# A change to a kernel

A Trainium2 kernel in raw Bass. Each change is traced through the code before it is run; then its result is given, and at the end why.

## The inputs

From the reference program:

~~~python
kernel_name = 'mk_perceiver_d1_seqx_r4_5b818a'
~~~

The reference program's inputs, by name, type and shape:

~~~text
x: float32 [2, 256, 256]
ctx_1024: float32 [2, 4096, 256]
L0_xattn_w_q: float32 [256, 1024]
L0_xattn_w_k: float32 [256, 1024]
L0_xattn_w_v: float32 [256, 1024]
L0_xattn_w_o: float32 [1024, 256]
L0_attn_wq: float32 [256, 256]
L0_attn_wk: float32 [256, 256]
L0_attn_wv: float32 [256, 256]
L0_attn_wo: float32 [256, 256]
L0_ffn_Wg: float32 [256, 8]
L0_ffn_bg: float32 [8]
L0_ffn_W1: float32 [8, 256, 256]
L0_ffn_b1: float32 [8, 256]
L0_ffn_W2: float32 [8, 256, 256]
L0_ffn_b2: float32 [8, 256]
~~~

## The kernel

This version passes the check below. Parts that the changes do not touch are left out, as marked.

~~~python
import math
from contextlib import ExitStack
import concourse.bass as bass
from concourse import mybir
FP32 = mybir.dt.float32
FP16 = mybir.dt.float16
BF16 = mybir.dt.bfloat16
ALU = mybir.AluOpType
ACT = mybir.ActivationFunctionType
AX = mybir.AxisListType
P = 128
B, TQ, TK, D = 2, 256, 4096, 256
# ... lines 13 to 15 left out
XH, XD = 16, 64
HP = XH // 2
STEPS = HP * B
SLOTS = TK // P
KCH = TK // 512
CS = 512 // P
WS = 16.0
XSCALE = XD ** -0.5 / WS
MS = 256.0
SH, SD = 16, 16
E, F = 8, 256
EPS = 1e-5
ES = 256.0
IQ = 12
DV = 7
TC = 9
# ... lines 32 to 41 stand in the diff
K_AT = {s: j for s, p in enumerate(PARTS) for w, j, half in p if w == "k" and half}
V_AT = {s: j for s, p in enumerate(PARTS) for w, j, half in p if w == "v" and half}
# ... lines 44 to 58 stand in the diff
XN_BANK, GATE_BANK = 2, 3
AVERAGE_AT = (24, 27)
PLACE_BANKS = ((0, 1), (4, 5))
ROWS_AHEAD = 3
LN_AT, ROOT_AT, XT_AT = 13, 15, 18
SPLIT_K_AT, SPLIT_V_AT = 16, 12
NU = 2 * KCH
NP = 8
# ... lines 67 to 72 stand in the diff
    def sb(name, shape, dt=FP32):
        return stack.enter_context(nc.sbuf_tensor(name, shape, dt))
    def sem(name):
        return stack.enter_context(nc.semaphore(name))
    with stack:
        ps = stack.enter_context(nc.psum_tensor("ps", [P, 8, 512], FP32))
        ctx_hi = sb("ctx_hi", [P, B, NC, TK], FP16)
        ctx_lo = sb("ctx_lo", [P, B, NC, TK], FP16)
        k1 = sb("k1", [P, B, 2, TK], FP16)
        k2 = sb("k2", [P, B, 2, TK], FP16)
        q1 = sb("q1", [P, B, 2, TQ], FP16)
        q2 = sb("q2", [P, B, 2, TQ], FP16)
# ... lines 85 to 91 stand in the diff
        o_norm = sb("o_norm", [P, TQ])
        x_sb = sb("x_sb", [P, NT, D])
        xn = sb("xn", [P, NT, D])
        xnT = sb("xnT", [P, NC, T])
        wqk_raw = sb("wqk_raw", [P, B, 2, NC, P])
        wk_hi = sb("wk_hi", [P, B, NC, P], FP16)
        wk_lo = sb("wk_lo", [P, B, NC, P], FP16)
        wv_raw = sb("wv_raw", [P, B, NC, P])
        wv_hi = sb("wv_hi", [P, B, NC, P], FP16)
        wv_lo = sb("wv_lo", [P, B, NC, P], FP16)
        wo_raw = sb("wo_raw", [P, B, D])
        m_part = sb("m_part", [P, KCH, 2, 2])
# ... lines 104 to 115 left out
        p_hi = probs[:, NX:NP, :, :].rearrange("p n h q -> p (n h q)").bitcast(FP16) \
            .rearrange("p (n h q) -> p n h q", n=NP, h=2)
        p_lo = psums[:, :, :, :, :].rearrange("p b k h q -> p (b k h q)").bitcast(FP16) \
            .rearrange("p (n h q) -> p n h q", n=NP, h=2)
# ... lines 120 to 172 left out
        b2_sb = o_raw[0:E, :]
# ... lines 174 to 181 left out
        s_ln = sem("s_ln")
# ... lines 183 to 186 left out
        s_th = sem("s_th")
        s_tl = [sem("s_tl0"), sem("s_tl1")]
# ... lines 189 to 199 left out
        s_qh = sem("s_qh")
        s_kh = sem("s_kh")
        s_vc = sem("s_vc")
        s_mr = sem("s_mr")
        s_exp = sem("s_exp")
        s_ql = sem("s_ql")
        s_kl = sem("s_kl")
        s_red = sem("s_red")
        s_mn = sem("s_mn")
        s_mz = sem("s_mz")
        s_hi = sem("s_hi")
        s_lo = sem("s_lo")
# ... lines 212 to 218 stand in the diff
        s_yx = sem("s_yx")
        s_ya = sem("s_ya")
        s_aw = sem("s_aw")
        s_ew = sem("s_ew")
        s_eh = sem("s_eh")
        s_el = sem("s_el")
        s_xl = sem("s_xl")
        s_hh = sem("s_hh")
        s_hl = sem("s_hl")
        s_small = sem("s_small")
        s_out = sem("s_out")
# ... lines 230 to 239 left out
        s_qx = sem("s_qx")
        s_lx = sem("s_lx")
# ... lines 242 to 267 left out
        def at_least(eng, semaphore, count):
            if not (isinstance(count, int) and count <= 0):
                eng.wait_ge(semaphore, count)
        def context_pair(u):
            j, b = divmod(u, 2)
            return b, j // 2, j % 2, slice(512 * j, 512 * (j + 1))
        def slot_of(hp, b, s):
            return hp * (B * SLOTS) + (b * SLOTS + s)
        def step_of(hp, b):
            return hp * B + b
        def load_count(n, par, each):
            return (n - par) * (each // 2) + each
        def split_by_dve(n, s):
            return n * len(DVE_HI) + DVE_HI.index(s) + 1
        def first_step(hp, b):
            return isinstance(hp, int) and hp == 0 and b == 0
        def prepares(hp, b):
            return not (isinstance(hp, int) and hp == HP - 1 and b == B - 1)
        def row_bank(i, b):
            return (4, 5, PM)[(8 * b + i) % 3]
        def attn_units():
            return [(((b * 4 + g) * 2 + kt) * 2 + jj, b * 4 + g, b, g, kt, jj) for b in range(B)
                    for g in range(4) for kt in range(2) for jj in range(2)]
        def tail_sp(sp):
            sp.dma_start(gw_sb[:, :, :], gw.rearrange("(c p) e -> p c e", p=P)).then_inc(s_small, 16)
            sp.dma_start(gb_sb[:, :], gb.rearrange("(a e) -> a e", a=1)).then_inc(s_small, 16)
            sp.wait_ge(s_v, (STEPS - 1) * KCH)
            for i, w in enumerate((aq, ak, av, ao)):
                sp.dma_start(a_raw[:, i, :, :], w.rearrange("(t p) n -> p t n", p=P)).then_inc(s_aw, 16)
            sp.wait_ge(s_sc, (STEPS - 1) * SLOTS)
            for raw, w in ((w2_raw, w2), (w1_raw, w1)):
                sp.dma_start(raw.rearrange("p (m n) -> p m n", n=F),
                             w.rearrange("e (c p) n -> p (e c) n", p=P)).then_inc(s_ew, 16)
            sp.wait_ge(s_yx, STEPS)
# ... lines 302 to 308 left out
        def tail_constants(pool):
# ... lines 310 to 315 left out
            for base, step, mult in ((0, -32, 1), (15, 32, -1)):
                done += 1
                pool.wait_ge(s_tc, done)
                nc.gpsimd.affine_select(out=head_rows[:, :], in_=head_rows[:, :],
                                        compare_op=ALU.is_ge, fill=0.0, base=base,
                                        pattern=[[step, 4]], channel_multiplier=mult) \
# ... lines 322 to 325 left out
            nc.gpsimd.tensor_copy(gather[:, 112:128].rearrange("p (j r) -> p j r", r=4),
                                  head_rows[:, :].unsqueeze(2).to_broadcast([P, 4, 4]))
# ... lines 328 to 334 left out
        def zero_rows(pool):
            pool.wait_ge(s_v, (STEPS - 1) * KCH)
# ... lines 337 to 340 left out
        def tail_pool(pool):
            pool.wait_ge(s_pv, STEPS * SLOTS)
# ... lines 343 to 355 left out
            for gg in range(8):
# ... lines 357 to 361 left out
                nc.gpsimd.tensor_tensor(
# ... lines 363 to 365 left out
                    ALU.add).then_inc(s_ra, 1)
# ... lines 367 to 370 left out
        def turn_weights(pe, w):
            if w == 0:
                pe.wait_ge(s_aw, 4 * 16)
                pe.wait_ge(s_red, STEPS * NU)
                pe.wait_ge(s_ya, STEPS - 1)
# ... lines 376 to 384 left out
        def take_turned(act, w):
            act.wait_ge(s_at, w + 1)
            if w < 2:
                if w == 0:
                    act.wait_ge(s_vone, 1)
                nc.scalar.activation(
                    aqk_T[:, w, :, :, 0:SD].rearrange("p c h d -> p (c h) d"),
                    ps[:, TURN_BANK[w], :].rearrange("p (h d) -> p h d", d=SD),
                    ACT.Copy, scale=(1.0, -2.0)[w]).then_inc(s_ac, 1)
            else:
                if w == 2:
                    act.wait_ge(s_v, STEPS * KCH)
                nc.scalar.activation(avo_T[:, w - 2, :, :].rearrange("p c n -> p (c n)"),
                                     ps[:, TURN_BANK[w], :], ACT.Copy).then_inc(s_ac, 1)
        def transposes_batch(pe, b):
# ... lines 400 to 402 left out
            for c in range(NC):
                for t in range(2):
                    mm = pe.transpose(ps[:, TURN_X[b], (2 * c + t) * P:(2 * c + t + 1) * P],
                                      xn[:, 2 * b + t, c * P:(c + 1) * P], ident[:, :])
            mm.then_inc(s_xt, 1)
        def take_batch(act, b):
            act.wait_ge(s_xt, NC + b + 1)
            nc.scalar.activation(xnT[:, :, b * TQ:(b + 1) * TQ],
                                 ps[:, TURN_X[b], :].rearrange("p (c t) -> p c t", c=NC), ACT.Copy) \
                .then_inc(s_xc, 1)
        def tail_pe(pe, turn_last, last_output):
            def turn(b, bank):
# ... lines 415 to 419 left out
            def turn_output(b):
                pe.wait_ge(s_on2, b + 1)
                turn(b, OUT_BANKS[b][0])
            def project_output(b):
                pe.wait_ge(s_xc, NC + B + b + 1)
                for t in (2 * b, 2 * b + 1):
                    cols = slice(t % 2 * D, (t % 2 + 1) * D)
# ... lines 427 to 430 left out
            def turn_normalised(b):
# ... lines 432 to 434 left out
                turn(b, XN_BANK)
# ... lines 436 to 451 left out
            def qk(i, b):
                w, g = divmod(i, 4)
                n = 8 * b + i
                if n == 2:
                    pe.wait_ge(s_ya, STEPS)
# ... lines 457 to 464 left out
            def lengths(i, b):
                w = i // 4
                pe.wait_ge(s_sq, 8 * b + i + 1)
                pe.matmul(ps[:, row_bank(i, b), 0:TQ], sel[:, w, :], square[:, i % 2, 0:TQ],
                          start=False, stop=True, skip_group_check=True).then_inc(s_nm, 1)
# ... lines 470 to 478 left out
            def place_rows(b):
# ... lines 480 to 484 left out
                for g in range(4):
                    for w in range(2):
                        if g >= 1:
                            pe.wait_ge((s_pq, s_pk)[w], 4 * b + g)
                        rows = slice(64 * w, 64 * w + 64)
                        for i in range(3):
                            mm = pe.matmul(ps[:, PLACE_BANKS[b][w], 0:TQ], place[rows, w, i, g, :],
                                           inv_p[rows, i, b * TQ:(b + 1) * TQ],
# ... lines 493 to 502 left out
            pe.wait_ge(s_or, STEPS)
# ... lines 504 to 510 left out
            def distances(m, b, g, kt, jj):
# ... lines 512 to 516 left out
                keys = slice((2 * b + kt) * P, (2 * b + kt + 1) * P)
                queries = slice(b * TQ, (b + 1) * TQ)
                for j in (2 * jj, 2 * jj + 1):
                    rows = slice(32 * j, 32 * j + 32)
                    for i, (k_part, q_part) in enumerate(((0, 0), (0, 1), (1, 0))):
                        pe.matmul(ps[:, j, 0:TQ], qkx[rows, 1, k_part, g, keys],
                                  qkx[rows, 0, q_part, g, queries], start=(i == 0), stop=(i == 2))
                    mm = pe.matmul(ps[:, j, TQ:2 * TQ], rk[rows, g, keys], rq[rows, g, queries],
# ... lines 525 to 557 left out
            turn_output(0)
# ... lines 559 to 565 left out
            turn_output(1)
# ... lines 567 to 624 left out
        def expert_quarter(k):
            raw, parts = ((w2_raw, w2_p), (w1_raw, w1_p))[k // 4]
            experts = slice(k % 4 * (E // 4), (k % 4 + 1) * (E // 4))
            return [raw[:, k % 4 * 1024:(k % 4 + 1) * 1024]] + \
                [parts[:, i, experts, :, :].rearrange("p e c n -> p (e c n)") for i in range(2)]
        def split_experts_high(act, k):
            if k == 0:
                act.wait_ge(s_ew, 32)
                act.wait_ge(s_v, (STEPS - 1) * KCH)
            if k == 4:
                act.wait_ge(s_v, STEPS * KCH)
            raw, high, _ = expert_quarter(k)
            nc.scalar.activation(high, raw, ACT.Copy, scale=ES).then_inc(s_eh, 1)
        def split_experts_low(dve, k):
            dve.wait_ge(s_eh, k + 1)
            raw, high, low = expert_quarter(k)
            nc.vector.scalar_tensor_tensor(low, raw, ES, high, ALU.mult, ALU.subtract) \
                .then_inc(s_el, 1)
        def tail_act(act, take_turned_output):
            def take_values(b):
                act.wait_ge(s_vp, 2 * b + 2)
                for t in (2 * b, 2 * b + 1):
                    nc.scalar.activation(vx[:, t, :, 0:SD],
                                         ps[:, t, 0:D].rearrange("p (h d) -> p h d", d=SD),
                                         ACT.Copy).then_inc(s_vx, 1)
# ... lines 650 to 656 left out
            def rows(i, b):
                w, g = divmod(i, 4)
                tokens = slice(b * TQ, (b + 1) * TQ)
# ... lines 660 to 662 left out
            def rows_step(i, b):
                if i < 8:
                    squares(i, b)
                if i >= 1:
                    rows(i - 1, b)
            def take_placed(b, g):
                act.wait_ge(s_pl, 8 * b + 2 * g + 1)
                nc.scalar.activation(rq[:, g, b * TQ:(b + 1) * TQ], ps[:, PLACE_BANKS[b][0], 0:TQ],
                                     ACT.Copy).then_inc(s_pq, 1)
# ... lines 672 to 674 left out
            for i in range(9):
                rows_step(i, 0)
                if i == 3:
                    root_of_variance(act, 2, slice(2, NT))
# ... lines 679 to 702 left out
            def take_turned_xn(n, b, bank):
                act.wait_ge(s_xt, NC + B + n)
                nc.scalar.activation(xnT[:, :, b * TQ:(b + 1) * TQ],
                                     ps[:, bank, :].rearrange("p (c t) -> p c t", c=NC), ACT.Copy) \
                    .then_inc(s_xc, 1)
            def take_normalised(b):
                act.wait_ge(s_xt, NC + 2 * B + b + 1)
                nc.scalar.activation(xnT_p[:, 0, :, b * TQ:(b + 1) * TQ],
                                     ps[:, XN_BANK, :].rearrange("p (c t) -> p c t", c=NC), ACT.Copy)
# ... lines 712 to 726 left out
            root_of_variance(act, 3, slice(0, 2))
            take_turned_xn(2, 1, OUT_BANKS[1][0])
            take_normalised(0)
            root_of_variance(act, 4, slice(2, NT))
            act.wait_ge(s_bt, 1)
            nc.scalar.activation(b1_T[:, :], ps[:, 7, 0:E * NC], ACT.Copy).then_inc(s_bc, 1)
# ... lines 733 to 735 left out
            for i in range(E * NC + 1):
# ... lines 737 to 742 left out
                if i == 1:
                    act.wait_ge(s_bt, 2)
                    nc.scalar.activation(best_T[:, :], ps[0:E, 7, :], ACT.Copy, scale=ES) \
                        .then_inc(s_bc, 1)
                    nc.scalar.activation(best_b[:, :], ps[0:E, 7, :], ACT.Copy).then_inc(s_bc, 1)
                if i >= 1:
# ... lines 749 to 751 left out
                    nc.scalar.activation(hid_p[:, (i - 1) % 4, 0, :], hid_m[:, (i - 1) % 2, :],
                                         ACT.Copy).then_inc(s_hh, 1)
        def row_vectors(dve):
# ... lines 755 to 759 left out
            def ones_at(out, columns):
                return nc.vector.tensor_reduce(out, columns, AX.XY if len(columns.shape) > 2 else AX.X,
                                               ALU.add)
# ... lines 763 to 770 left out
            sign, value, first, temp = (rvec[:, i:i + 1] for i in range(6, 10))
            nc.vector.tensor_tensor(first, r0, r1, ALU.add)
            link(nc.vector.tensor_tensor(temp, r2, r3, ALU.add))
            nc.vector.tensor_scalar(value, rk_, 1e6, rq_, ALU.mult, ALU.add).then_inc(s_vec, 1)
            dve.wait_ge(s_vec, 1)
            link(nc.vector.tensor_tensor(value, value, temp, ALU.mult))
            link(nc.vector.tensor_tensor(temp, r2, r3, ALU.subtract))
            link(nc.vector.tensor_tensor(sign, rk_, rq_, ALU.subtract))
            link(nc.vector.tensor_tensor(temp, temp, sign, ALU.mult))
            link(nc.vector.tensor_tensor(sign, r0, r1, ALU.subtract))
            nc.vector.tensor_tensor(sign, sign, temp, ALU.add).then_inc(s_vec, 1)
            assert done[0] == DV
        def tail_dve(dve, variance, normalised):
            def residual(b):
                dve.wait_ge(s_y, b + 1)
                rows = x_sb[:, 2 * b:2 * b + 2, :].rearrange("p t c -> p (t c)")
                nc.vector.tensor_tensor(rows, rows, ps[:, OUT_BANKS[b][1], :], ALU.add) \
                    .then_inc(s_x1, 1)
                dve.wait_ge(s_x1, b + 1)
            def low_xnT(b):
                dve.wait_ge(s_xc, NC + 2 * B + b + 1)
                cols = slice(b * TQ, (b + 1) * TQ)
# ... lines 793 to 795 left out
            def low_rows(i, b):
                w, g = divmod(i, 4)
                tokens = slice(b * TQ, (b + 1) * TQ)
                dve.wait_ge(s_qx, 8 * b + i + 1)
                nc.vector.scalar_tensor_tensor(
                    qkx[:, w, 1, g, tokens], ps[:, row_bank(i, b), 0:TQ], vecs[:, 1 - w:2 - w],
                    qkx[:, w, 0, g, tokens], ALU.add, ALU.subtract).then_inc(s_lx, 1)
            for i in range(3):
                low_rows(i, 0)
            variance(2, slice(2, NT))
            normalised(2, slice(2, NT))
            for i in range(3, 8):
                low_rows(i, 0)
            def inverses(b, k):
                cols = slice(b * TQ, (b + 1) * TQ)
                v, t, tt, ts = inv[:, cols], inv_t[:, cols], nc.vector.tensor_tensor, \
                    nc.vector.tensor_scalar
                if k == 0:
                    dve.wait_ge(s_sl, 8 * (b + 1))
                    i = ts(v, ps[:, 6, cols], -1.0, 1.0, ALU.mult, ALU.add)
                elif k == 1:
                    i = ts(t, v, 0.0, 1e-18, ALU.is_equal, ALU.mult)
                elif k == 2:
                    i = tt(v, v, t, ALU.add)
                elif k == 3:
                    i = nc.vector.reciprocal(v, v)
                elif k == 4:
                    i = ts(v, v, rvec[:, 6:7], 0.0, ALU.mult, ALU.max)
                elif k == 5:
                    i = ts(t, v, 0.0, rvec[:, 7:8], ALU.is_gt, ALU.mult)
                elif k == 6:
                    i = nc.vector.scalar_tensor_tensor(v, v, rvec[:, 8:9], t, ALU.mult, ALU.add)
                elif k % 2 == 1:
# ... lines 829 to 843 left out
            def ratios(m, gg, kt, jj):
# ... lines 845 to 847 left out
                heads = slice(2 * jj, 2 * jj + 2)
# ... lines 849 to 852 left out
                nc.vector.scalar_tensor_tensor(part, ps[:, heads, TQ:2 * TQ], 1e6, part,
                                               ALU.min, ALU.mult).then_inc(s_rt, 1)
# ... lines 855 to 859 left out
            def normalise(b):
                dve.wait_ge(s_ot, 4 * (b + 1))
                o = ps[:, 6:8, :].rearrange("p t (h d) -> p t h d", h=SH)
                for t in range(2):
                    i = nc.vector.reciprocal(orec[:, b, t, :], o[:, t, :, SD])
                i.then_inc(s_dv, 1)
                dve.wait_ge(s_dv, DV + b + 1)
                for t in range(2):
                    i = nc.vector.tensor_tensor(
                        xn[:, 2 * b + t, :].rearrange("p (h d) -> p h d", h=SH), o[:, t, :, 0:SD],
                        orec[:, b, t, :].unsqueeze(2).to_broadcast([P, SH, SD]), ALU.mult)
# ... lines 871 to 888 left out
            variance(3, slice(0, 2))
# ... lines 890 to 892 left out
            normalised(3, slice(0, 2))
            residual(1)
            variance(4, slice(2, NT))
            normalised(4, slice(2, NT))
            low_xnT(0)
            low_xnT(1)
            def per_token(v):
                return v.unsqueeze(2).to_broadcast([P, NT, E])
# ... lines 901 to 907 left out
            nc.vector.tensor_reduce(gs[:, 1, :], ge[:, :, :], AX.X, ALU.add).then_inc(s_g, 1)
            dve.wait_ge(s_g, 3)
            nc.vector.reciprocal(gs[:, 1, :], gs[:, 1, :]).then_inc(s_g, 1)
            dve.wait_ge(s_g, 4)
            nc.vector.tensor_tensor(lg[:, :, :], ge[:, :, :], per_token(gs[:, 1, :]), ALU.mult) \
# ... lines 913 to 920 left out
            nc.vector.tensor_tensor(best[:, :, :], best[:, :, :], rank[:, :, :], ALU.mult) \
# ... lines 922 to 927 left out
            for i in range(E * NC):
# ... lines 929 to 933 left out
                nc.vector.tensor_tensor(hid_m[:, i % 2, :], hid[:, i % 2, :], ps[:, 6 + e % 2, :],
                                        ALU.mult).then_inc(s_hm, 1)
            for t in range(NT):
                dve.wait_ge(s_y, B + E * NC + t)
                nc.vector.scalar_tensor_tensor(x_sb[:, t, :], ps[:, t, 0:D], 1.0 / ES, x_sb[:, t, :],
                                               ALU.mult, ALU.add).then_inc(s_x1, 1)
        block = stack.enter_context(nc.Block())
        @block.sync
        def _(sp):
            wqk_cols = [w.rearrange("(c p) n -> p c n", p=P) for w in (wq, wk)]
            wv_cols = wv.rearrange("(c p) n -> p c n", p=P)
            def load_wqk(par, hp):
                for i, w in enumerate(wqk_cols):
                    sp.dma_start(wqk_raw[:, par, i, :, :], w[:, :, bass.ds(hp * P, P)]) \
# ... lines 948 to 953 left out
            def copy_k2(n, par):
                for half in range(2):
                    sp.wait_ge(s_kh, n * (2 * KCH) + KCH * (half + 1))
                    keys = slice(half * (TK // 2), (half + 1) * (TK // 2))
                    for h in range(2):
                        rows = slice(64 * h, 64 * h + 64)
                        sp.dma_start(k2[rows, par, h, keys], k1[rows, par, h, keys]) \
# ... lines 961 to 975 left out
            def step(hp, b):
# ... lines 977 to 982 left out
                if prepares(hp, b):
                    at_least(sp, s_wvl, n)
                    load_wv(1 - b, hp + b)
                at_least(sp, s_yx, n - 1)
# ... lines 987 to 994 left out
        def _(pe):
            def transposes_x():
                pe.wait_ge(s_ln, LN)
                for c in range(NC):
                    for t in range(NT):
                        mm = pe.transpose(ps[:, MX + c, t * P:(t + 1) * P],
                                          xn[:, t, c * P:(c + 1) * P], ident[:, :])
                    mm.then_inc(s_xt, 1)
            def transposes_ctx(u):
                b, n, half, _ = context_pair(u)
                pe.wait_ge(s_ctx[2 * b + n % 2], 16 * (n // 2 + 1))
                for c in range(NC):
                    if u >= 1:
                        pe.wait_ge((s_tl[0], s_th)[c], (1, 2)[c] * u)
                    for t in range(4):
                        mm = pe.transpose(ps[:, TURNED[c], t * P:(t + 1) * P],
                                          stage[b][:, n % 2, 4 * half + t, c * P:(c + 1) * P],
                                          ident[:, :])
                    mm.then_inc(s_tp, 1)
            def project_q(n, par):
# ... lines 1015 to 1021 stand in the diff
            def project_k(j, n, par, halves=(0, 1)):
                if 0 in halves:
                    at_least(pe, s_kl, n * KCH + j)
                    if j == 0:
                        pe.wait_ge(s_wkl, n + 1)
                keys = slice(512 * j, 512 * (j + 1))
                for c in halves:
                    for i, (w, y) in enumerate(((wk_hi, ctx_hi), (wk_hi, ctx_lo), (wk_lo, ctx_hi))):
                        mm = pe.matmul(ps[:, PK, :], w[:, par, c, :], y[:, par, c, keys],
                                       start=(c == 0 and i == 0), stop=(c == 1 and i == 2))
                if 1 in halves:
                    mm.then_inc(s_k, 1)
            def project_v(j, n, par, halves=(0, 1)):
                if 0 in halves:
                    at_least(pe, s_vl, n * KCH + j)
                    if j == 0:
                        pe.wait_ge(s_wvl, n + 1)
                for t in [2 * half + i for half in halves for i in range(2)]:
                    toks = slice((CS * j + t) * P, (CS * j + t + 1) * P)
                    k = 0
                    for c in range(NC):
                        for y, w in ((ctx_hi, wv_hi), (ctx_hi, wv_lo), (ctx_lo, wv_hi)):
                            mm = pe.matmul(ps[:, PV, t * P:(t + 1) * P], y[:, par, c, toks],
                                           w[:, par, c, :], start=(k == 0), stop=(k == 5))
                            k += 1
                if 1 in halves:
                    mm.then_inc(s_v, 1)
            def maxima(u, n, par):
                j, t = divmod(u, 2)
                bank = MX
                if n == 0:
# ... lines 1053 to 1071 stand in the diff
                                      ident[:, :])
                mm.then_inc(s_tt, 1)
            def project_o(n, par):
                pe.wait_ge(s_te, n + 1)
                pe.wait_ge(s_wo[par], load_count(n, par, 16))
                for t in range(2):
                    mm = pe.matmul(ps[:, PM, t * TQ:(t + 1) * TQ], o_turn[:, t * P:(t + 1) * P],
                                   wo_raw[:, par, :], start=True, stop=True)
                mm.then_inc(s_yx, 1)
            def scores(g, s, n, par):
                at_least(pe, s_exp, g - 1)
                if s == 0:
                    pe.wait_ge(s_mr, n + 1)
                    pe.wait_ge(s_kl, n * KCH + KCH)
                if s % (SLOTS // 2) == 0:
                    pe.wait_ge(s_k2[2 * s // SLOTS], (n + 1) * 32)
                keys = slice(s * P, (s + 1) * P)
                for h in range(2):
                    cols = slice(h * TQ, (h + 1) * TQ)
                    pe.matmul(ps[:, SC + s % 2, cols], k1[:, par, h, keys], q1[:, par, h, :],
                              start=True, stop=False)
                    mm = pe.matmul(ps[:, SC + s % 2, cols], k2[:, par, h, keys], q2[:, par, h, :],
                                   start=False, stop=True)
                mm.then_inc(s_sc, 1)
            def pv(g, s, n):
                pe.wait_ge(s_lo, g + 1)
                if s == 0:
                    at_least(pe, s_or, n)
                if s % CS == 0:
# ... lines 1101 to 1140 stand in the diff
                        pv(slot_of(hp, b, s - LAG), s - LAG, n)
                    elif not first:
                        pv(slot_of(hp, b, s - LAG), SLOTS + s - LAG, n - 1)
                    if s == Q_AT and more:
                        project_q(n + 1, 1 - b)
                    for what, j, half in PARTS[s]:
                        if what == "k" and more:
                            project_k(j, n + 1, 1 - b, (half,))
                        elif what == "v" and j:
                            project_v(j, n, b, (half,))
                        elif what == "v" and more:
                            project_v(0, n + 1, 1 - b, (half,))
                    if s == XT_AT and not more:
                        transposes_batch(pe, 0)
                    if s in TURN_AT and not more:
                        turn_weights(pe, TURN_AT[s])
            pe.wait_ge(s_const, 3)
            for j in range(KCH + 2):
                if j < KCH:
                    transposes_ctx(2 * j)
                if j == 0:
                    transposes_x()
                    pe.wait_ge(s_xc, NC)
# ... lines 1164 to 1169 stand in the diff
                        pe.wait_ge(s_tl[c], 2 * (j - 1) + 1)
                    project_k(j - 1, 0, 0)
                if j >= 2:
                    maxima(2 * (j - 2), 0, 0)
                if j < KCH:
# ... lines 1175 to 1180 stand in the diff
                pe.wait_ge(s_tl[c], 2 * KCH)
            pe.wait_ge(s_red, NU)
            for hp in range(HP):
                step(hp, 0)
                step(hp, 1)
            for s in range(SLOTS - LAG, SLOTS):
                pv((STEPS - 1) * SLOTS + s, s, STEPS - 1)
            tail_pe(pe, lambda: turn_output(STEPS - 1), lambda: project_o(STEPS - 1, 1))
        @block.scalar
        def _(act):
            def split_k(n, par):
                act.wait_ge(s_wqk[par], load_count(n, par, 32))
                at_least(act, s_k, (n - 1) * KCH)
                nc.scalar.activation(wk_hi[:, par, :, :], wqk_raw[:, par, 1, :, :], ACT.Copy,
                                     scale=WS).then_inc(s_wkh, 1)
            def split_v(n, par):
                act.wait_ge(s_wv[par], load_count(n, par, 16))
                at_least(act, s_v, (n - 1) * KCH)
                nc.scalar.activation(wv_hi[:, par, :, :], wv_raw[:, par, :, :], ACT.Copy,
                                     scale=WS).then_inc(s_wvh, 1)
            def take_q(n, par):
                act.wait_ge(s_q, n + 1)
# ... lines 1203 to 1209 stand in the diff
                for h in range(2):
                    rows = slice(64 * h, 64 * h + 64)
                    nc.scalar.activation(k1[rows, par, h, 512 * j:512 * (j + 1)], ps[rows, PK, :],
                                         ACT.Copy).then_inc(s_kh, 1)
            def take_v(j, n):
                act.wait_ge(s_v, n * KCH + j + 1)
                at_least(act, s_pv, n * SLOTS + CS * (j - NV + 1))
                nc.scalar.activation(v_sb[:, j % NV, :, :, XD:2 * XD],
                                     ps[:, PV, :].rearrange("p (t h d) -> p t h d", t=CS, h=2),
                                     ACT.Copy).then_inc(s_vc, 1)
            def take_turned_output(n):
                act.wait_ge(s_tt, n + 1)
                at_least(act, s_yx, n)
                nc.scalar.activation(o_turn[:, :], ps[:, PM, 0:TQ], ACT.Copy).then_inc(s_te, 1)
            def take_max(n, par):
                act.wait_ge(s_mt, n + 1)
                nc.scalar.activation(q2[64:P, par, 0, :], ps[64:P, PM, 0:TQ], ACT.Copy,
                                     scale=1.0 / MS)
                nc.scalar.activation(q2[0:64, par, 1, :], ps[0:64, PM, 0:TQ], ACT.Copy,
                                     scale=1.0 / MS).then_inc(s_mr, 1)
            def context(u):
                b, _, _, keys = context_pair(u)
                for c in range(NC):
                    act.wait_ge(s_tp, 2 * u + c + 1)
                    i = nc.scalar.activation(ctx_hi[:, b, c, keys], ps[:, TURNED[c], :], ACT.Copy)
                    if c == 1:
                        if u >= 4:
                            act.wait_ge(s_tl[1], u - 3)
                        i = nc.scalar.activation(copies[:, u % 4, :], ps[:, TURNED[c], :], ACT.Copy)
                    i.then_inc(s_th, 1)
            def step(hp, b):
                n, more = step_of(hp, b), prepares(hp, b)
                for s in range(SLOTS):
# ... lines 1243 to 1245 left out
                    if s in ACT_HI:
                        at_least(act, s_pv, g - NP + 1)
                        nc.scalar.activation(p_hi[:, s % NP, :, :], scored, ACT.Exp, scale=XSCALE)
                    at_least(act, s_lo, g - NX + 1)
                    nc.scalar.activation(p_raw[:, s % NX, :, :], scored, ACT.Exp, scale=XSCALE) \
                        .then_inc(s_exp, 1)
                    if s == OT_AT and not first_step(hp, b):
                        take_turned_output(n - 1)
                    if s == M_AT and more:
                        take_max(n + 1, 1 - b)
                    if s == Q_AT and more:
                        take_q(n + 1, 1 - b)
                    if s in K_AT and more:
# ... lines 1259 to 1261 left out
                    elif s in V_AT and more:
# ... lines 1263 to 1265 left out
                    if s == SPLIT_V_AT and more:
                        split_v(n + 1, 1 - b)
                    if s == ROOT_AT and not more:
                        root_of_variance(act, 1, slice(0, 2))
                    if s == XT_AT and not more:
                        take_batch(act, 0)
                    if s in TURN_AT and not more:
                        take_turned(act, TURN_AT[s])
                    if s in EXPERTS_AT and not more:
                        split_experts_high(act, EXPERTS_AT.index(s))
            root_of_variance(act, 0, slice(0, NT))
            for j in range(KCH + 1):
                if j < KCH:
                    context(2 * j)
                if j == 0:
                    act.wait_ge(s_xt, NC)
                    for c in range(NC):
                        nc.scalar.activation(xnT[:, c, :], ps[:, MX + c, :], ACT.Copy) \
# ... lines 1284 to 1290 left out
                if j == KCH:
# ... lines 1292 to 1294 left out
                if j < KCH:
# ... lines 1296 to 1300 left out
            tail_act(act, lambda: take_turned_output(STEPS - 1))
        @block.vector
        def _(dve):
# ... lines 1304 to 1306 left out
            def variance(i, tiles):
# ... lines 1308 to 1313 left out
                nc.vector.tensor_scalar(var[:, tiles], mv[:, tiles, 1], EPS, None, ALU.add) \
                    .then_inc(s_ln, 1)
            def normalised(i, tiles):
# ... lines 1317 to 1319 left out
                ln_link(nc.vector.reciprocal(r, r), LN * i + 4)
                ln_link(nc.vector.tensor_tensor(nw, r, r, ALU.mult), LN * i + 5)
                ln_link(nc.vector.tensor_tensor(nw, nw, v, ALU.mult), LN * i + 6)
                ln_link(nc.vector.tensor_scalar(nw, nw, -0.5, 1.5, ALU.mult, ALU.add), LN * i + 7)
                ln_link(nc.vector.tensor_tensor(r, r, nw, ALU.mult), LN * i + 8)
                for t in range(NT)[tiles]:
                    last = nc.vector.tensor_scalar(xn[:, t, :], x_sb[:, t, :], mv[:, t, 0:1],
                                                   rstd[:, t:t + 1], ALU.subtract, ALU.mult)
# ... lines 1328 to 1331 left out
            def low_part(lo, raw, hi):
                return nc.vector.scalar_tensor_tensor(
                    lo.rearrange("p c n -> p (c n)"), raw.rearrange("p c n -> p (c n)"), WS,
                    hi.rearrange("p c n -> p (c n)"), ALU.mult, ALU.subtract)
            def split_k(n, par):
                dve.wait_ge(s_wkh, n + 1)
                low_part(wk_lo[:, par, :, :], wqk_raw[:, par, 1, :, :], wk_hi[:, par, :, :]) \
                    .then_inc(s_wkl, 1)
            def split_v(n, par):
                dve.wait_ge(s_wvh, n + 1)
                low_part(wv_lo[:, par, :, :], wv_raw[:, par, :, :], wv_hi[:, par, :, :]) \
                    .then_inc(s_wvl, 1)
            def take_q(n, par):
# ... lines 1345 to 1351 stand in the diff
                keys = slice(512 * j, 512 * (j + 1))
                for h in range(2):
                    dve.wait_ge(s_kh, n * (2 * KCH) + 2 * j + h + 1)
                    rows, other = slice(64 * h, 64 * h + 64), slice(64 - 64 * h, P - 64 * h)
                    i = nc.vector.tensor_tensor(k1[other, par, h, keys], ps[rows, PK, :],
                                                k1[rows, par, h, keys], ALU.subtract)
                i.then_inc(s_kl, 1)
            def maxima(u, n):
                j, t = divmod(u, 2)
                dve.wait_ge(s_mx, n * NU + u + 1)
                if u == 0:
                    at_least(dve, s_mn, n)
                bank = SC if isinstance(n, int) and n == 0 and t == 1 else MX
                nc.vector.tensor_reduce(m_part[:, j, t, :], ps[:, bank:bank + 2, :], AX.X, ALU.max) \
                    .then_inc(s_red, 1)
            def take_max(n):
                dve.wait_ge(s_red, n * NU + NU)
                at_least(dve, s_mt, n)
                nc.vector.tensor_reduce(m_neg[:, :, 0:P:64], m_part[:, :, :, :].rearrange(
                    "p j t h -> p t h j"), AX.X, ALU.max, negate=True).then_inc(s_mn, 1)
            def context(u):
                b, _, _, keys = context_pair(u)
                dve.wait_ge(s_th, 2 * u + 1)
                nc.vector.tensor_tensor(ctx_lo[:, b, 0, keys], ps[:, TURNED[0], :],
                                        ctx_hi[:, b, 0, keys], ALU.subtract).then_inc(s_tl[0], 1)
            def take_v(j, n):
                dve.wait_ge(s_vc, n * KCH + j + 1)
                chunk = v_sb[:, j % NV, :, :, :]
                nc.vector.tensor_tensor(chunk[:, :, :, 0:XD],
                                        ps[:, PV, :].rearrange("p (t h d) -> p t h d", t=CS, h=2),
                                        chunk[:, :, :, XD:2 * XD], ALU.subtract).then_inc(s_vl, 1)
            def split_p(g, s):
                dve.wait_ge(s_exp, g + 1)
                at_least(dve, s_pv, g - NP + 1)
                nc.vector.tensor_copy(p_hi[:, s % NP, :, :].rearrange("p h q -> p (h q)"),
                                      p_raw[:, s % NX, :, :].rearrange("p h q -> p (h q)")) \
                    .then_inc(s_hi, 1)
# ... lines 1389 to 1410 stand in the diff
                at_least(dve, s_ya, n - 1)
                rows = x_sb[:, 2 * par:2 * par + 2, :].rearrange("p t c -> p (t c)")
                nc.vector.tensor_tensor(rows, rows, ps[:, PM, :], ALU.add).then_inc(s_ya, 1)
            def step(hp, b):
                n, more, first = step_of(hp, b), prepares(hp, b), first_step(hp, b)
                for s in range(SLOTS):
                    if s == OUT_AT and not first:
                        take_output(n - 1, slot_of(hp, b, -1))
                    if s in MAX_AT and more:
                        maxima(MAX_AT[s], n + 1)
                    if s == max(MAX_AT) and more:
# ... lines 1422 to 1424 left out
                    if s == Q_AT and more:
                        take_q(n + 1, 1 - b)
                    if s in K_AT and more:
# ... lines 1428 to 1430 left out
                    elif s in V_AT and more:
                        take_v(0, n + 1)
                    if s == NORM_AT and not first:
                        normalise(n - 1)
                    if s == Y_AT and not first:
# ... lines 1436 to 1438 left out
                    if s == SPLIT_V_AT and more:
                        split_v(n + 1, 1 - b)
                    if s == LN_AT and not more:
                        dve.wait_ge(s_ya, STEPS - 1)
                        layernorm(1, slice(0, 2))
                    if s in EXPERTS_AT and not more:
                        split_experts_low(dve, EXPERTS_AT.index(s))
            dve.wait_ge(s_x, 16)
            layernorm(0, slice(0, NT))
# ... lines 1448 to 1451 left out
            for j in range(KCH + 2):
                if j < KCH:
# ... lines 1454 to 1461 left out
                if j == KCH:
                    take_v(0, 0)
                if 1 <= j <= KCH:
                    take_k(j - 1, 0, 0)
                if j < KCH:
                    context(2 * j + 1)
                if j >= 2:
                    maxima(2 * (j - 2), 0)
                    maxima(2 * (j - 2) + 1, 0)
# ... lines 1471 to 1476 left out
            take_output(STEPS - 1, STEPS * SLOTS - 1)
            normalise(STEPS - 1)
            add_output(STEPS - 1, 1)
            dve.wait_ge(s_ya, STEPS)
            tail_dve(dve, variance, normalised)
        @block.gpsimd
        def _(pool):
            nc.gpsimd.memset(ident[:, :], 0.0).then_inc(s_const, 1)
            nc.gpsimd.memset(v_sb[:, :, :, :, 2 * XD:OW], WS).then_inc(s_const, 1)
# ... lines 1486 to 1494 left out
            for u in range(2 * KCH):
                b, _, _, keys = context_pair(u)
                pool.wait_ge(s_th, 2 * u + 2)
                nc.gpsimd.tensor_tensor(ctx_lo[:, b, 1, keys], copies[:, u % 4, :],
                                        ctx_hi[:, b, 1, keys], ALU.subtract).then_inc(s_tl[1], 1)
            pool.wait_ge(s_tl[1], 2 * KCH)
# ... lines 1501 to 1503 left out
            def step(hp, b):
                n = step_of(hp, b)
                for s in range(SLOTS):
# ... lines 1507 to 1513 left out
                    at_least(pool, s_pv, g - NP + 1)
                    nc.gpsimd.tensor_tensor(p_lo[:, s % NP, :, :].rearrange("p h q -> p (h q)"),
                                            p_raw[:, s % NX, :, :].rearrange("p h q -> p (h q)"),
                                            p_hi[:, s % NP, :, :].rearrange("p h q -> p (h q)"),
# ... lines 1518 to 1525 left out
def kernel(**inputs):
# ... lines 1527 to 1532 left out
    for name in _INS:
        a = _np.ascontiguousarray(inputs[name])
        arrays[f"in_{name}_dram"] = a
        args.append(nc.dram_tensor(f"in_{name}_dram", a.shape, _mybir.dt.from_np(a.dtype),
                                   kind="ExternalInput").ap())
    args.append(nc.dram_tensor("out_0_dram", (B, TQ, D), FP32, kind="ExternalOutput").ap())
# ... lines 1539 to 1541 left out
~~~

## The check

Each version is built for the chip and then run in the instruction-level simulator with its race detector on. The run must end, and the outputs must be finite and agree with the reference within bounds. A version can fail by a data race, a semaphore race, a deadlock, NaN or inf, wrong values, a read of memory that it has not written, or a refusal by the build. The simulator fills memory that was never written with NaN and refuses most reads of bytes that still belong to an earlier tile.

## Change 1, to the kernel above

~~~diff
--- before.py
+++ after.py
@@ -32,10 +32,10 @@
 LN = 9
 SC = 0
 ACC = 2
+PM = 3
 PK = 4
 PV = 5
 MX = 6
-PM = 7
 TURNED = (2, 3)
 PLAN = ("k00", "k01 v10", "v11", "k10", "k11 v20", "v21", "k20", "k21", "v30", "k30 v31", "k31", "v40", "k40", "k41 v41", "v50", "k50", "k51 v51", "v60", "k60", "k61 v61", "k70", "k71", "v70", "v71", "", "", "", "v00", "v01", "", "", "")
 PARTS = [[(w[0], int(w[1]), int(w[2])) for w in p.split()] for p in PLAN]
@@ -44,15 +44,12 @@
 MAX_AT = {4: 0, 6: 1, 8: 2, 10: 3, 11: 4, 13: 5, 14: 6, 16: 7, 17: 8, 19: 9, 20: 10, 22: 11, 23: 12, 25: 13, 26: 14, 28: 15}
 Q_AT, OT_AT, Y_AT, M_AT = 0, 7, 12, 30
 LAG = 3
-MX_USES = {s: [("max", u)] for s, u in MAX_AT.items()}
-MX_USES.setdefault(OT_AT, []).append(("turn", 0))
-MX_USES.setdefault(Y_AT, []).append(("out", 0))
 OUT_AT, NORM_AT = LAG, LAG + 1
 ACT_HI = tuple(s for s in range(TK // P) if s % 4 != 1)
 DVE_HI = tuple(s for s in range(TK // P) if s not in ACT_HI)
 TURN_AT = {20: 0, 23: 1, 27: 2, 29: 3}
 TURN_BANK = (MX, MX + 1, PK, MX)
-TURN_X = (PK, ACC + 1)
+TURN_X = (PK, PM)
 RATIO = (0, 1, 3, 0, 1, 0, 2, 1)
 EXPERTS_AT = (13, 15, 18, 21, 27, 28, 30, 31)
 OUT_BANKS = ((6, 7), (0, 1))
@@ -67,6 +64,7 @@
 NX = 4
 NV = 4
 OW = XD + XD + 2
+AW = XD + 2
 PSHIFT = 6.0 * math.log(2.0) / XSCALE
 def perceiver(nc, x, ctx, wq, wk, wv, wo, aq, ak, av, ao, gw, gb, w1, b1, w2, b2, out):
     stack = ExitStack()
@@ -85,7 +83,7 @@
         v_sb = sb("v_sb", [P, NV, CS, 2, OW], FP16)
         probs = sb("probs", [P, NP, 2, TQ])
         psums = sb("psums", [P, B, 2, 2, TQ])
-        o_acc = sb("o_acc", [P, 2, 2, OW])
+        o_acc = sb("o_acc", [P, 2, 2, AW])
         o_rcp = sb("o_rcp", [P, 2, 2])
         o_raw = sb("o_raw", [P, TQ])
         o_turn = sb("o_turn", [P, TQ])
@@ -212,7 +210,6 @@
         s_vl = sem("s_vl")
         s_or = sem("s_or")
         s_rs = sem("s_rs")
-        s_oa = sem("s_oa")
         s_on = sem("s_on")
         s_tt = sem("s_tt")
         s_te = sem("s_te")
@@ -1015,7 +1012,7 @@
                 at_least(pe, s_mr, n)
                 pe.wait_ge(s_wqk[par], load_count(n, par, 32))
                 for c in range(NC):
-                    mm = pe.matmul(ps[:, PM, 0:TQ], wqk_raw[:, par, 0, c, :],
+                    mm = pe.matmul(ps[:, PM if n else PV, 0:TQ], wqk_raw[:, par, 0, c, :],
                                    xnT[:, c, par * TQ:(par + 1) * TQ],
                                    start=(c == 0), stop=(c == NC - 1))
                 mm.then_inc(s_q, 1)
@@ -1053,19 +1050,25 @@
                     bank = (MX, SC)[u % 2]
                     at_least(pe, s_red, u - 1)
                 pe.wait_ge(s_kh, n * (2 * KCH) + 2 * (j + 1))
-                if n == 0 and u == 0:
-                    pe.wait_ge(s_ql, 1)
+                if u == 0:
+                    pe.wait_ge(s_qh, n + 1)
+                if n:
+                    pe.wait_ge(s_red, n * NU + u)
                 for h in range(2):
                     rows = slice(64 * h, 64 * h + 64)
                     mm = pe.matmul(ps[:, bank + 1 - h, :], q1[rows, par, h, t * P:(t + 1) * P],
                                    k1[rows, par, h, 512 * j:512 * (j + 1)], start=True, stop=True)
                 mm.then_inc(s_mx, 1)
             def max_rows(n):
+                at_least(pe, s_ya, n - 1)
+                pe.wait_ge(s_ql, n + 1)
                 pe.wait_ge(s_mn, n + 1)
                 for t in range(2):
                     mm = pe.transpose(ps[:, PM, t * P:(t + 1) * P], m_neg[:, t, :], ident[:, :])
                 mm.then_inc(s_mt, 1)
             def turn_output(n):
+                if n < STEPS - 2:
+                    pe.wait_ge(s_ql, n + 3)
                 pe.wait_ge(s_on, n + 1)
                 for t in range(2):
                     mm = pe.transpose(ps[:, PM, t * P:(t + 1) * P], o_norm[:, t * P:(t + 1) * P],
@@ -1101,40 +1104,27 @@
                     pe.wait_ge(s_vl, n * KCH + s // CS + 1)
                 for h in range(2):
                     for t in range(2):
-                        queries, at = slice(t * P, (t + 1) * P), t * OW
+                        queries, at = slice(t * P, (t + 1) * P), (2 * h + t) * AW
                         value = v_sb[:, s // CS % NV, s % CS, h, :]
-                        pe.matmul(ps[:, ACC + h, at:at + 2 * XD + 1], p_hi[:, s % NP, h, queries],
-                                  value[:, 0:2 * XD + 1], start=(s == 0 and t == 0), stop=False,
+                        out = ps[:, ACC, at:at + XD + 1]
+                        pe.matmul(out, p_hi[:, s % NP, h, queries], value[:, XD:2 * XD + 1],
+                                  start=(s == 0 and h == 0 and t == 0), stop=False,
                                   skip_group_check=True)
-                        mm = pe.matmul(ps[:, ACC + h, at + XD:at + 2 * XD + 1],
-                                       p_lo[:, s % NP, h, queries], value[:, XD:2 * XD + 1],
+                        pe.matmul(ps[:, ACC, at:at + XD], p_hi[:, s % NP, h, queries],
+                                  value[:, 0:XD], start=False, stop=False, skip_group_check=True)
+                        mm = pe.matmul(out, p_lo[:, s % NP, h, queries], value[:, XD:2 * XD + 1],
                                        start=False, stop=(s == SLOTS - 1), skip_group_check=True)
                 mm.then_inc(s_pv, 1)
-            def shared_banks(n, use, before):
-                kind, u = before
-                if kind == "max":
-                    pe.wait_ge(s_red, (n + 1) * NU + u + 1)
-                elif kind == "q":
-                    pe.wait_ge(s_ql, n + 2)
-                elif kind == "turn":
-                    pe.wait_ge(s_te, n)
-                elif kind == "out":
-                    pe.wait_ge(s_ya, n)
-                if use[0] == "max":
-                    maxima(use[1], n + 1, (n + 1) % 2)
-                elif use[0] == "turn":
-                    turn_output(n - 1)
-                elif use[0] == "out":
-                    project_o(n - 1, (n - 1) % 2)
             def step(hp, b):
                 n, more, first = step_of(hp, b), prepares(hp, b), first_step(hp, b)
-                before = ("q", 0) if more else ("", 0)
                 for s in range(SLOTS):
                     scores(slot_of(hp, b, s), s, n, b)
-                    for use in MX_USES.get(s, ()):
-                        if more if use[0] == "max" else not first:
-                            shared_banks(n, use, before)
-                            before = use
+                    if s in MAX_AT and more:
+                        maxima(MAX_AT[s], n + 1, 1 - b)
+                    if s == OT_AT and not first:
+                        turn_output(n - 1)
+                    if s == Y_AT and not first:
+                        project_o(n - 1, 1 - b)
                     if s == M_AT and more:
                         max_rows(n + 1)
                     if s >= LAG:
@@ -1164,6 +1154,7 @@
                     project_q(0, 0)
                 if j == KCH:
                     pe.wait_ge(s_th, 4 * KCH)
+                    pe.wait_ge(s_ql, 1)
                     project_v(0, 0, 0)
                 if 1 <= j <= KCH:
                     for c in range(NC):
@@ -1175,6 +1166,8 @@
                     transposes_ctx(2 * j + 1)
                 if j >= 2:
                     maxima(2 * (j - 2) + 1, 0, 0)
+            pe.wait_ge(s_tl[0], 2 * KCH)
+            pe.wait_ge(s_th, 4 * KCH)
             max_rows(0)
             pe.wait_ge(s_const, 5)
             for c in range(NC):
@@ -1203,7 +1196,8 @@
                 for h in range(2):
                     for half in range(2):
                         i = nc.scalar.activation(q1[64 * half:64 * half + 64, par, h, :],
-                                                 ps[64 * h:64 * h + 64, PM, 0:TQ], ACT.Copy)
+                                                 ps[64 * h:64 * h + 64, PM if n else PV, 0:TQ],
+                                                 ACT.Copy)
                 i.then_inc(s_qh, 1)
             def take_k(j, n, par):
                 act.wait_ge(s_k, n * KCH + j + 1)
@@ -1345,7 +1339,8 @@
                 dve.wait_ge(s_qh, n + 1)
                 for h in range(2):
                     rows = slice(64 * h, 64 * h + 64)
-                    i = nc.vector.tensor_tensor(q2[rows, par, h, :], ps[rows, PM, 0:TQ],
+                    i = nc.vector.tensor_tensor(q2[rows, par, h, :],
+                                                ps[rows, PM if n else PV, 0:TQ],
                                                 q1[rows, par, h, :], ALU.subtract)
                 i.then_inc(s_ql, 1)
             def take_k(j, n, par):
@@ -1389,22 +1384,17 @@
             def take_output(n, g):
                 dve.wait_ge(s_pv, g + 1)
                 at_least(dve, s_on, n)
-                nc.vector.tensor_copy(
-                    o_acc[:, :, :, :].rearrange("p h t n -> p h (t n)"),
-                    ps[:, ACC:ACC + 2, 0:2 * OW]).then_inc(s_or, 1)
+                nc.vector.tensor_copy(o_acc[:, :, :, :].rearrange("p h t n -> p (h t n)"),
+                                      ps[:, ACC, 0:4 * AW]).then_inc(s_or, 1)
             def normalise(n):
                 dve.wait_ge(s_or, n + 1)
-                nc.vector.reciprocal(o_rcp[:, :, :], o_acc[:, :, :, 2 * XD]).then_inc(s_rs, 1)
-                nc.vector.tensor_tensor(o_raw[:, :].rearrange("p (h t d) -> p h t d", h=2, t=2),
-                                        o_acc[:, :, :, 0:XD], o_acc[:, :, :, XD:2 * XD],
-                                        ALU.add).then_inc(s_oa, 1)
+                nc.vector.reciprocal(o_rcp[:, :, :], o_acc[:, :, :, XD]).then_inc(s_rs, 1)
                 dve.wait_ge(s_rs, n + 1)
-                dve.wait_ge(s_oa, n + 1)
                 at_least(dve, s_tt, n)
                 nc.vector.tensor_tensor(
                     o_norm[:, :].rearrange("p (t h d) -> p h t d", h=2, t=2),
-                    o_raw[:, :].rearrange("p (h t d) -> p h t d", h=2, t=2),
-                    o_rcp[:, :, :].unsqueeze(3).to_broadcast([P, 2, 2, XD]), ALU.mult) \
+                    o_acc[:, :, :, 0:XD], o_rcp[:, :, :].unsqueeze(3).to_broadcast([P, 2, 2, XD]),
+                    ALU.mult) \
                     .then_inc(s_on, 1)
             def add_output(n, par):
                 dve.wait_ge(s_yx, n + 1)
~~~

### Trace

1. Hunks in order.
- Constants: `PM` goes from bank 7 to 3. `MX_USES` goes. `TURN_X` stays (4, 3) in numbers.
- `AW = 66`; `o_acc` shrinks to [P, 2, 2, 66]; semaphore `s_oa` goes.
- `project_q`, and both `take_q`, use bank 5 for n = 0 and bank 3 afterwards.
- `maxima` gains waits on `s_qh` and `s_red`; `max_rows` on `s_ya` and `s_ql`; `turn_output` on `s_ql`.
- `pv` packs four groups of 66 columns into bank 2.
- `shared_banks` goes; `step` calls its users directly.
- The prologue gains waits on `s_ql`, `s_tl[0]` and `s_th`.
- `take_output` and `normalise` use the new layout and no longer use `o_raw`.

2. Layout of `pv`. `at = (2 * h + t) * AW` gives 0, 66, 132, 198, and the last output column is 198 + 64 = 262. All of it is inside one 512-column bank. The order h, t, column equals `o_acc`'s dims, and `ps[:, ACC, 0:4 * AW]` is 264 columns = 2·2·66. The denominator is column 64. In `value[:, XD:2 * XD + 1]` the 64 high values come first and then the column that Pool's memset fills with `WS`, so `o_acc[:, :, :, XD]` is the right denominator.

3. Do the flags keep four groups in one bank alive? Only s = 0, h = 0, t = 0 has `start`. The Trainium skill's PSUM page says this clears the bits of the whole bank on the written quadrants, and that later matmuls overwrite where the bit is clear. Group 0 gets its bits on columns 0 to 64, then the low-value matmul adds on 0 to 63, then `p_lo` adds on 0 to 64. Groups 1 to 3 overwrite first through `out` at full width and then add. At s = 1 and s = 31 everything adds. The value is hi·hi + hi·lo + lo·hi, the same sum that `o_raw` formed earlier, so the result stays close.

4. Columns 65, 131, 197 and 263 are copied but no `pv` writes them. Is that an unwritten read? `transposes_ctx` writes all 512 columns of `TURNED[0]`, bank 2, in the prologue, so they hold old finite data. `normalise` reads only 0:XD and XD.

5. WAR on bank 2 and `o_acc`. At s = 0 of step n, `at_least(pe, s_or, n)` orders the clear after the copy. `take_output(n)` has `at_least(dve, s_on, n)`, and `s_on` now comes from the instruction that reads `o_acc` last. The reciprocal precedes it through `s_rs`. Removing `s_oa` removes its producer and its wait together. `o_raw` remains as storage for `b2_sb`; its old main-loop writer is gone, so the DMA into it has fewer hazards.

6. Bank 3 in the prologue. `TURNED[1]` is 3, so would `project_q(0)` have overwritten context data there? It writes PV, bank 5, and ACT and DVE choose the same bank for n = 0. The next writer of bank 5 is `project_v(0, 0, 0)`, which now follows `pe.wait_ge(s_ql, 1)`. `s_ql` follows `s_qh`, so both readers are covered. `take_q(0)` needs nothing from `project_v`, so no cycle appears; the prologue call sites are partly left out.

7. `max_rows(0)` writes bank 3. ACT increments `s_th` once for each c, 2 · 16 = 32 = `4 * KCH`, and the c = 1 increment is on the `copies` read. ACT completes in FIFO order, so 32 covers every read of bank 3; Pool reads `copies` and `ctx_hi`, not the bank. `s_tl[0]` at 16 covers DVE's reads of bank 2 before the first `pv`.

8. Bank 3 in a middle step, n = 5. `project_q(6)` at s = 0 has `at_least(pe, s_mr, 6)`: `take_max(5)` has read. `turn_output(4)` at s = 7 waits `s_ql` ≥ 7, and `take_q(6)` makes exactly 7. `project_o(4)` at s = 12 waits `s_te` ≥ 5, so `o_turn` was copied out. `max_rows(6)` at s = 30 waits `s_ya` ≥ 5, made by `add_output(4)`. Then `project_q(7)` waits `s_mr` ≥ 7. The ring is closed.

9. First step, n = 0: no turn and no output; `max_rows(1)` has `s_ya` count 0 (skipped), `s_ql` ≥ 2. Last step, n = 15: no `project_q`. `turn_output(14)` has 14 < 14 false, so it has no `s_ql` wait. Is `max_rows(15)` evacuated by then? `scores` at s = 0 waits `s_mr` ≥ 16, earlier on PE. In the tail `turn_output(15)` overwrites `project_o(14)`; `turn_weights` at s = 20 has waited `s_ya` ≥ 15. That closes as well.

10. `maxima`. For n = 1, u = 0 the waits are `s_qh` ≥ 2 and `s_red` ≥ 16. For u = 7, `s_red` ≥ 23, which is the reduction of u = 6, earlier in DVE's order. So banks 6 and 7 are free at each write. For n = 0, `s_red` ≥ u − 1 alternates (6, 7) and (0, 1). `q1` is complete at `s_qh`, incremented on the last of ACT's four writes. `s_ql` is no longer needed there because `take_q` now reads bank 5 or 3, which maxima do not write, and maxima do not read `q2`. Banks 6 and 7 pass to `turn_weights` after `s_red` ≥ `STEPS * NU`.

11. Deadlock: `max_rows(n + 1)` needs `add_output(n − 1)`, issued by DVE near s = 12, and `take_max` at the end of the maxima. Neither needs anything later on PE. `turn_output` at s = 7 needs `take_q` from s = 0. No backward edge shows.

12. Tail. `row_bank` is now (4, 5, 3), so n = 2, 5, 8, 11, 14 land in bank 3. n = 2 waits `s_ya` ≥ 16, so `add_output(15)` has read bank 3. But `TURN_X[1]` is also 3, and `take_values(1)` reads banks 2 and 3. Formerly the rows were in 7 and disjoint from both. Can `transposes_batch(pe, 1)` hit rows that are still unread? Its data comes from `normalised(2, ...)`, which DVE issues after `low_rows(2, 0)`, so n = 2 is drained. For n = 5 it depends on where PE issues the batch and on the waits of lines 400–402 and 457–464, which are left out, as are lines 504–510. The same holds for values against n = 8. This stays open.

13. Later bank 3 users include `GATE_BANK` and the distances of j = 3. Row n = 14 is drained before the inverses of batch 1 can matter, but the exact waits of `distances` are left out. `OUT_BANKS` and bank 6 gain space, since rows have left bank 7.

14. Operands: `normalise` multiplies `o_acc[:, :, :, 0:XD]` [P, 2, 2, 64] by a broadcast of the same shape into a rearranged `o_norm`, all SBUF and FP32. The copy has one PSUM input. SBUF use falls.

15. Weighing: the main loop and the prologue close in full. The riskiest printed new access is `max_rows` and `turn_output` in bank 3, closed by `at_least(pe, s_ya, n - 1)` and `pe.wait_ge(s_ql, n + 3)`. The remaining doubt is row bank 3 in the tail against batch 1's transposes and values, whose waits are not printed; a fault there would be a data race. The forecast is a pass with that reservation.

Verdict before the run: it passes the check (chance of passing: 62 in 100).

### Result

The version failed with a data race.

~~~text
PsumBankConflict: PSUM bank conflict (core 0): PE WRITE(ps) and the earlier DVE READ(ps) both use PSUM bank 3, partitions 0-31, and nothing orders them: the earlier instruction is DVE instruction #1004 and engine PE is only synchronized with DVE instructions through #1003.
Prior Instruction I-22255 : DVE TensorScalarPtr wait:S[s_qx]>=6 out=[dt.float16@k1_set+6656:[[16384, 128], [1, 256]]] in=[dt.float32@ps_set+1536:[[4096, 128], [1, 256]], dt.float32@vecs_set:[[3, 128], [1, 1]], dt.float16@k1_set+4608:[[16384, 128], [1, 256]]] op0=AluOpType.add reverse0=False op1=AluOpType.subtract reverse1=False apply_transpose=False is_tensor_scalar_addr=False is_scalar_tensor_tensor=True is_tensor_tensor_scan=False negate_second_output=False  update:S[s_lx]++1
Current Instruction I-15444 :  PE Matmult wait:S[s_ln]>=27 out=[dt.float32@ps_set+1536:[[4096, 128], [1, 128]]] in=[dt.float32@ident_set:[[128, 128], [1, 128]], dt.float32@xn_set+512:[[1024, 128], [1, 128]]] start_tensor_calc=True stop_tensor_calc=True is_transpose=True tile_size=(128, 128) tile_position=(0, 0) 
~~~

## Trying a fix

Step 12 found it. `s_qx` >= 6 marks `low_rows(5, 0)` (DVE #1004) reading `ps_set+1536`, bank 3; `s_ln` >= 27 and `xn_set+512` mark `transposes_batch(pe, 1)`. `PM = 3` set it off. Keeping rows in bank 7 also spares values and distances.

~~~diff
--- before.py
+++ after.py
@@ -282,5 +282,5 @@
             return not (isinstance(hp, int) and hp == HP - 1 and b == B - 1)
         def row_bank(i, b):
-            return (4, 5, PM)[(8 * b + i) % 3]
+            return (4, 5, MX + 1)[(8 * b + i) % 3]
         def attn_units():
             return [(((b * 4 + g) * 2 + kt) * 2 + jj, b * 4 + g, b, g, kt, jj) for b in range(B)
~~~

Rows return to banks 4, 5 and 7, disjoint from `TURN_X[1]` and from values in banks 2 and 3. Row n = 2 follows `s_ya` >= 16, hence `s_te` >= 16, which puts ACT past its read of turned weights in bank 7. Batch 1's transposes wait for `s_ln` >= 27, after `add_output` read bank 3. The remaining risk is a left-out tail line using `PM`, or a later fault that this one hid. Chance of passing: 88 in 100.

The patched version passed the check.

The run confirms that moving only the row bank removes the reported race and that no later fault stops the check; the patched version was not run on a chip. The patch cures the fault with disjoint banks and adds no wait. It gives up bank 7 as free space during the tail's rows. That values and distances would also have collided in bank 3 is a guess at left-out waits, which no run tested.

## Why change 1 failed

The rule, from the message and the Trainium skill's PSUM page, is that two engines using one bank and quadrant must be ordered. Before the change rows used bank 7 and the transpose bank 3, so no order was needed.

A chip can be harmed too: the page gives `PSUM_COLLISION` and wrong read data for an overlap, and an earlier transpose would replace rows that the low part still needs.

The trace in hindsight. Step 12 found both users of bank 3 and named n = 5 against batch 1. It then left the pair open, and step 15 forecast a pass as if an unseen wait would order them.

Printed code pointed the other way. `low_rows(i, 0)` for 3 to 7 comes after `normalised(2, slice(2, NT))`, so batch 1's data can be ready before the read at i = 5. Three row banks give PE reason to await only the row three earlier: i = 7 needs i = 4. Batch 1's turned input must exist before its own rows start at n = 8, the next row in bank 3 after n = 5. The message settles that no wait protected the transpose: there PE is synchronized with DVE only through #1003, and the read at i = 5 is #1004. Where PE issues the batch is in left-out lines.

Step 13 claims that row n = 14 is drained early enough without any line to show it. It is also wrong that bank 6 gains space: the rows left bank 7 and had never used bank 6.

The values against n = 8, also raised in step 12, were not reported. In the patched version that row is in bank 7, while `take_values` reads banks 0 to 3, so this overlap is absent.

To carry over. When a change renumbers a PSUM bank constant, evaluate every helper and table that uses it, printed in the diff or not. For each bank and quadrant that two users newly share, require that accesses by different engines are ordered, directly or through a chain of waits, up to the earlier user's last access; a wait on the new writer's input data does not count if that reader is issued after the input.
